# A change to a kernel

A Trainium2 kernel in raw Bass. Each change is traced through the code before it is run; then its result is given, and at the end why.

## The inputs

From the reference program:

~~~python
kernel_name = 'mk_audio_tower_d1_tok_audfeat1024_r4_31e672'
~~~

The reference program's inputs, by name, type and shape:

~~~text
x: float32 [32, 375, 80]
L0_tok_W1: float32 [640, 256]
L0_tok_b1: float32 [256]
L0_tok_W2: float32 [256, 256]
L0_tok_b2: float32 [256]
L0_tok_gamma: float32 [256]
L0_tok_beta: float32 [256]
L0_attn_kernel: float32 [3, 16, 256, 64]
L0_attn_WO: float32 [1, 1024, 256]
L0_ffn_shared_up: float32 [1, 256, 1024]
L0_ffn_shared_down: float32 [1, 1024, 256]
L0_ffn_routed_up: float32 [8, 256, 1024]
L0_ffn_routed_down: float32 [8, 1024, 256]
L0_ffn_router_w: float32 [256, 8]
~~~

## The kernel

This version passes the check below. Parts that the changes do not touch are left out, as marked.

~~~python
from contextlib import ExitStack
import concourse.bass as bass
from concourse import mybir
ALU = mybir.AluOpType
ACT = mybir.ActivationFunctionType
F32 = mybir.dt.float32
F32R = mybir.dt.float32r
I32 = mybir.dt.int32
U32 = mybir.dt.uint32
AX = mybir.AxisListType.X
P = 128
EPS = 1e-5
# ... lines 13 to 21 left out
def audio_tower_kernel(nc, x, W1, b1, W2, b2, gamma, beta, qkv_w, WO, sh_up, sh_down, rt_up, rt_down, router_w, out):
    B, L, D = x.shape
# ... lines 24 to 31 left out
    GB = 4
    NG = B // GB
    N = GB * TP
    NT = B * TP
# ... lines 36 to 38 left out
    F = sh_up.shape[2]
    FC = F // P
    E = rt_up.shape[0]
    ET = 256
    MAXT = -(-B * SL // ET)
# ... lines 44 to 46 left out
    ln_out = nc.dram_tensor("ln_out", (NG, P, 2, MC * N), F32).ap()
    slots = nc.dram_tensor("slots", (E * CAP, HD), F32).ap()
    base = nc.dram_tensor("base", (NG, TP, GB * HD), F32).ap()
    with ExitStack() as ctx:
# ... lines 51 to 57 left out
        wA = sb(ctx, "wA", [P, 2, 4096], F32R)
# ... lines 59 to 66 left out
        top_p = sb(ctx, "top_p", [TP, B, 2])
        slot = sb(ctx, "slot", [TP, 2, B], U32)
        tiles_i = sb(ctx, "tiles_i", [1, 2, E], I32)
        gcols = lambda g: bass.ds(g * N, N)
        with ExitStack() as c:
# ... lines 72 to 83 left out
            stats = sb(c, "stats", [P, MC, NG, 6])
# ... lines 85 to 113 left out
            def in_pairs(eng, step):
                with eng.Fori(0, NG // 2 - 1) as i:
                    step(i * 2, 0)
                    step(i * 2 + 1, 1)
                step(NG - 2, 0)
                step(NG - 1, 1, more=False)
            @block.sync
            def _(sp):
# ... lines 122 to 154 left out
                with sp.Fori(4, NG) as g:
# ... lines 156 to 158 left out
            def _(pool):
# ... lines 160 to 171 left out
                for t, w in ((0, wA), (1, wB)):
                    pool.wait_ge(attn_raw, 64 * (t + 1))
                    for q in range(4):
                        cols = slice(q * 1024, (q + 1) * 1024)
                        pool.tensor_tensor(w[:, HI, cols], raw_w[:, cols], zero_c[:, 0:1].broadcast_to([P, 1024]), ALU.add).then_inc(attn_hi, 1)
# ... lines 177 to 181 left out
            def _(pe):
                def turn(g, b):
                    if b == 0:
                        pe.wait_ge(x_in, (g + 1) * 32)
                    if b >= 2 or not (isinstance(g, int) and g == 0):
                        pe.wait_ge(grp_lo, g * GB + (b - 1))
                    for q in range(3):
                        ins = pe.transpose(tr_ps[0:KC[q], b % 2, q, 0:FG], frames[:, b, KO[q]:KO[q] + KC[q]],
                                           ident[0:FG, 0:FG])
                    ins.then_inc(turned, 1)
# ... lines 192 to 212 left out
                def step(g, par, more=True):
                    for m in range(MC):
                        layer1(g, par, m)
                        for b in range(2 * m, 2 * m + 2):
                            if more:
                                turn(g + 1, b)
                    layer2(g)
                pe.wait_ge(consts, 5)
                for b in range(GB):
                    turn(0, b)
# ... lines 223 to 255 left out
            def _(dve):
# ... lines 257 to 296 left out
                dve.wait_ge(bn_seen, NG * MC)
# ... lines 298 to 359 left out
        with ExitStack() as c:
# ... lines 361 to 397 left out
            def tiles(kind):
# ... lines 399 to 401 left out
                t += ["v20", "v21", "q5", "k5", "v22", "v23", "q6", "k6"] + ["router", "xt0", "xt1"] * behind
# ... lines 403 to 409 left out
            SERIES = {"start": ["mean1", "var1", "q0", "k0"], "drain": ["mean2", "var2", "router", "xt0", "xt1", "logits", "rank"]}
            SERIES.update({kind: tiles(kind) for kind in ("first", "middle", "last")})
            def number(g, tile, back=0):
                bank = bank_of(tile)
                series = {kind: [t for t in ts if bank_of(t) == bank] for kind, ts in SERIES.items()}
                size = {kind: len(ts) for kind, ts in series.items()}
                before = size["start"] + size["first"]
                if not isinstance(g, int):
                    return (g - 1) * size["middle"] + (before + series["middle"].index(tile) + 1 - back * size["middle"])
                g -= back
                if g < 0:
                    return series["start"].index(tile) + 1
                if g == 0:
                    return size["start"] + series["first"].index(tile) + 1
                if g < NG - 1:
                    return before + (g - 1) * size["middle"] + series["middle"].index(tile) + 1
                before += (NG - 2) * size["middle"]
                if g == NG - 1:
                    return before + series["last"].index(tile) + 1
                return before + size["last"] + series["drain"].index(tile) + 1
# ... lines 430 to 432 left out
            def begin(pe, g, tile):
                ge(pe, taken[bank_of(tile)], number(g, tile) - 1)
# ... lines 435 to 462 left out
            def logits_tile(pe, g, n):
                pe.wait_ge(taken[1], number(g, "router"))
# ... lines 465 to 481 left out
            def square(act, g, i, n):
                act.wait_ge(taken[1], number(g, "mean%d" % (i + 1)))
                ge(act, ln[i]["rstd"], n)
                act.activation(sq[i][:, :, :], dev[i][:, :, :], ACT.Square).then_inc(ln[i]["sq"], 1)
            def root(act, g, i, n):
                act.wait_ge(filled[0], number(g, "var%d" % (i + 1)))
                ge(act, ln[i]["scaled"], n)
                act.activation(var[i][:, :], pj_ps[:, 0, 0:N], ACT.Identity, bias=eps_c[:, :]).then_inc(taken[0], 1)
                act.wait_ge(taken[0], number(g, "var%d" % (i + 1)))
# ... lines 491 to 498 left out
            def hi(act, g, i, n):
                act.wait_ge(ln[i]["out"], n + 1)
                if i == 0:
                    for b in range(2):
                        if not (isinstance(g, int) and g < 0):
                            act.wait_ge(filled[b], number(g, "v3%d" % (2 + b)))
# ... lines 505 to 508 left out
            def take_rows(act, g, r, n):
                act.wait_ge(filled[0], number(g, "xt%d" % r))
# ... lines 511 to 517 left out
            def deviation(dve, g, i, n):
                dve.wait_ge(filled[1], number(g, "mean%d" % (i + 1)))
                ge(dve, ln[i]["lo"], n)
                if i == 1:
                    ge(dve, kept, n)
                    if not (isinstance(n, int) and n == 0):
                        dve.wait_ge(filled[0], number(g, "xt1", back=1))
# ... lines 525 to 537 left out
            def take_router(dve, g):
                dve.wait_ge(filled[1], number(g, "router"))
# ... lines 540 to 544 left out
            def route(dve, n, step, at=None):
# ... lines 546 to 550 left out
                elif step == "max":
                    done(dve.tensor_reduce(row_mx[:, :], ex[:, :, :], AX, ALU.max))
                elif step == "shift":
                    dve.tensor_tensor(ex[:, :, :], ex[:, :, :], wide(row_mx[:, :]), ALU.subtract
                                      ).then_inc(logits_shifted, 1)
                elif step == "sum":
                    dve.wait_ge(logits_exp, n + 1)
                    done(dve.tensor_reduce(row_sum[:, :], ex[:, :, :], AX, ALU.add))
                elif step == "recip":
                    done(dve.reciprocal(row_sum[:, :], row_sum[:, :]))
                elif step == "scale":
                    done(dve.tensor_tensor(ex[:, :, :], ex[:, :, :], wide(row_sum[:, :]), ALU.mult))
                elif step == "top":
# ... lines 564 to 567 left out
                elif step == "index":
# ... lines 569 to 572 left out
                elif step == "expert":
                    done(dve.tensor_copy(idx[:, :, :], top_i[:, :, 0:2]))
                elif step == "masks":
# ... lines 576 to 579 left out
                elif step == "both":
                    dve.tensor_tensor(both[:, :, :], mask[:, 0, :, :], mask[:, 1, :, :], ALU.add).then_inc(masks_done, 1)
                elif step == "rank":
                    ranks = at[:, 0:GB * E].rearrange("p (b e) -> p b e", e=E)
                    done(dve.tensor_tensor(rank[:, :, :], ranks, next_row[:, :].unsqueeze(1).broadcast_to(small), ALU.add))
                elif step == "pick":
# ... lines 586 to 588 left out
                elif step == "slots":
                    dve.tensor_reduce(slot_f[:, :, :], pick[:, :, :, :], AX, ALU.add).then_inc(slots_known, 1)
# ... lines 591 to 594 left out
            def take_ranks(dve, g, n):
                dve.wait_ge(filled[1], number(g, "rank"))
                route(dve, n, "rank", pj_ps[0:TP, 1, 0:(GB + 1) * E])
                dve.wait_ge(r_chain, n * R_STEPS + 10)
                dve.tensor_tensor(next_row[:, :], next_row[:, :], pj_ps[0:TP, 1, GB * E:(GB + 1) * E], ALU.add
                                  ).then_inc(taken[1], 1)
            def take_logits(dve, g, n):
                dve.wait_ge(filled[1], number(g, "logits"))
# ... lines 603 to 615 left out
            def keep(pool, n):
                pool.wait_ge(ln[1]["out"], n + 1)
                pool.tensor_tensor(hT[:, :, gcols(n)], hT[:, :, gcols(n)], dev[1][:, :, :], ALU.add).then_inc(kept, 1)
            def scatter(pool, n, i, rows_at):
                if i == 0:
                    pool.wait_ge(slots_set, n + 1)
                    pool.wait_ge(taken[0], rows_at)
                    pool.wait_ge(cleared, E * 16)
                    pool.sem_inc(sending, 1)
                b, k = divmod(i, 2)
                pool.indirect_dma_start(
                    out=slots, out_offset=bass.IndirectOffsetOnAxis(ap=slot_now[0:SL, k, b:b + 1], axis=0),
                    in_=x_rows[0:SL, b, :], in_offset=None).then_inc(scattered, 16)
# ... lines 629 to 635 left out
            def run(eng, start, group, drain):
                start()
                group(0, False, True)
                with eng.Fori(1, NG - 1) as g:
                    group(g, True, True)
                group(NG - 1, True, False)
                drain()
            @block.sync
            def _(sp):
# ... lines 645 to 648 left out
                sp.dma_start(raw2[:, 2048:4096].rearrange("p (c n) -> p c n", c=FC),
# ... lines 650 to 653 left out
                with sp.Fori(0, NG - 1) as g:
                    store_split(sp, g)
                sp.wait_ge(cleared, E * 16)
                sp.wait_ge(stored, (NG - 1) * 16)
                load_split(sp, 0)
            @block.tensor
            def _(pe):
# ... lines 661 to 671 left out
                def qk_tile(g, tile):
# ... lines 673 to 675 left out
                    for m in range(MC):
                        for wp, dp in PASSES:
                            at = m * 2048 + t * 1024 + j * P
                            ins = pe.matmul(pj_ps[:, t, 0:N], wA[:, wp, at:at + P], xg[:, dp, m, :],
# ... lines 680 to 682 left out
                def scores(g, u):
                    j, half = divmod(u, 2)
                    if not half:
                        for t in range(2):
                            pe.wait_ge(taken[t], number(g, "qk"[t] + str(j), back=0 if j else 1))
# ... lines 688 to 693 left out
                def turn(g, u):
                    ge(pe, turned_out, g * NU + u)
                    pe.wait_ge(scaled, g * NU + (u + 1))
                    for i in range(4):
                        ins = pe.transpose(t_ps[:, i * TP:(i + 1) * TP], prob[:, u % 4, i, :], ident[0:TP, 0:TP])
                    ins.then_inc(turned, 1)
                def values(g, u):
                    j, half = divmod(u, 2)
                    if u % 4 == 0:
                        for b in range(2, 4):
                            pe.wait_ge(taken[b % 2], number(g, "v%d%d" % (j // 2, b)))
# ... lines 705 to 723 left out
                def group(g, behind, ahead):
                    V = {0: "00 01", 1: "02 03", 3: "10 11", 5: "12 13", 7: "20 21", 9: "22 23", 11: "30 31", 12: "32 33"}
                    for s in range(NU):
# ... lines 727 to 735 left out
                        for lag, what in ((2, turn), (3, values)):
                            if s >= lag:
                                what(g, s - lag)
                            elif behind:
# ... lines 740 to 745 left out
                        elif s in (1, 3) and behind:
# ... lines 747 to 774 left out
                def drain():
                    g = NG - 1
                    turn(g, NU - 2)
                    values(g, NU - 3)
                    turn(g, NU - 1)
# ... lines 780 to 785 left out
            def _(act):
                def take(g, tile):
                    act.wait_ge(filled[0], number(g, tile))
# ... lines 789 to 820 left out
                def group(g, behind, ahead):
                    V = {0: "00", 1: "02", 3: "10", 5: "12", 7: "20", 9: "22", 11: "30", 12: "32"}
                    for s in range(NU):
# ... lines 824 to 835 left out
                        elif behind:
# ... lines 837 to 840 left out
                        elif behind:
# ... lines 842 to 862 left out
                        if not ahead and s >= 13:
                            shared_hi(s - 13)
                def shared_hi(q):
                    act.wait_ge(filled[1], number(NG - 1, "k7"))
                    act.wait_ge(raw2_in, 32)
                    cols = slice(q * 1024, (q + 1) * 1024)
                    act.activation(wA[:, HI, cols], raw2[:, cols], ACT.Copy).then_inc(sh_hi, 1)
                def start():
                    normalise_batch(0)
                    square(act, -1, 0, 0)
                    root(act, -1, 0, 0)
                    halve(act, 0, 0)
                    hi(act, -1, 0, 0)
                    act.wait_ge(ring_zero, 4)
                    take_q(-1, 0, 0)
                def drain():
# ... lines 879 to 888 stand in the diff
                def take(g, tile):
                    dve.wait_ge(filled[1], number(g, tile))
                def take_k(g, j, n):
                    take(g, "k%d" % j)
                    ge(dve, scores_done, n * NU + 2 * (j - 1))
                    for h in range(2):
                        rows = slice(h * DH, (h + 1) * DH)
                        ins = dve.tensor_copy(kB[rows, j % 2, :, h, :],
                                              pj_ps[rows, 1, 0:N].rearrange("p (b t) -> p b t", b=GB))
                    ins.then_inc(taken[1], 1)
                def take_v(g, tile):
                    jj, b = int(tile[1]), int(tile[2])
                    take(g, tile)
                    ge(dve, pv_done, g * NU + 4 * (jj - 1))
                    dve.tensor_copy(v_rows[:, jj % 2, b, :], pj_ps[0:TP, 1, 0:VW]).then_inc(taken[1], 1)
                def add(n):
                    dve.wait_ge(wo_done, n * NJ + NJ)
                    for m in range(MC):
                        ins = dve.tensor_tensor(hT[:, m, gcols(n)], hT[:, m, gcols(n)], y_ps[:, m, 0:N], ALU.add)
                    ins.then_inc(h_added, 1)
# ... lines 909 to 916 left out
                def total(g, u):
                    dve.wait_ge(exp_done, g * NU + (u + 1))
                    ge(dve, scaled, g * NU + (u - 1))
                    dve.tensor_reduce(sm[:, u % 2, :], prob[:, u % 4, :, 0:SL], AX, ALU.add).then_inc(sum_done, 1)
                    dve.wait_ge(sum_done, g * NU + (u + 1))
                    dve.reciprocal(rc[:, u % 2, :], sm[:, u % 2, :]).then_inc(recip_done, 1)
                def take_o(g, u):
# ... lines 924 to 926 left out
                    for h in range(2):
                        rows = slice(h * DH, (h + 1) * DH)
                        clips = slice(2 * half, 2 * half + 2)
                        ins = dve.tensor_tensor(oT[rows, j % 2, LO, clips, :], o4[rows, :, h, :],
                                                oT[rows, j % 2, HI, clips, :], ALU.subtract)
# ... lines 932 to 937 left out
                def group(g, behind, ahead):
                    V = {0: "01", 1: "03", 3: "11", 5: "13", 7: "21", 9: "23", 11: "31", 12: "33"}
                    for s in range(NU):
# ... lines 941 to 947 left out
                        elif behind:
# ... lines 949 to 957 left out
                        elif behind:
# ... lines 959 to 963 left out
                        if s == 3 and behind:
                            add(g - 1)
# ... lines 966 to 981 left out
                        if not ahead and s >= 14:
                            shared_lo(s - 14)
                def shared_lo(q):
                    dve.wait_ge(sh_hi, q + 1)
                    cols = slice(q * 1024, (q + 1) * 1024)
                    dve.tensor_tensor(wA[:, LO, cols], raw2[:, cols], wA[:, HI, cols], ALU.subtract)
                def start():
                    for e in range(E):
                        dve.memset(next_row[:, e:e + 1], float(e * CAP))
                        ins = dve.memset(numbers[:, e:e + 1], float(e))
                    ins.then_inc(numbers_set, 1)
                    dve.wait_ge(numbers_set, 1)
                    deviation(dve, -1, 0, 0)
                    normalise(dve, 0, 0)
                    lo(dve, 0, 0)
                    dve.wait_ge(ring_zero, 4)
                    take_k(-1, 0, 0)
                def drain():
# ... lines 1000 to 1010 stand in the diff
                def group(g, behind, ahead, scattering=True):
                    for u in range(NU):
                        pool.wait_ge(recip_done, g * NU + (u + 1))
                        p = prob[:, u % 4, :, 0:SL]
                        pool.tensor_tensor(p, p, rc[:, u % 2, :].unsqueeze(2).broadcast_to([TP, 4, SL]), ALU.mult
                                           ).then_inc(scaled, 1)
                        if ahead:
                            if u == 4:
                                newton(pool, 0, g + 1, 0)
                            if u == 8:
                                newton(pool, 0, g + 1, 1)
                        if behind:
                            if u == 6:
                                newton(pool, 1, g - 1, 0)
                            if u == 7:
# ... lines 1026 to 1028 left out
                        if scattering and u < 2 * GB:
                            scatter(pool, g - 2, u, number(g, "xt1", back=1))
                def start():
                    pool.memset(kB[:, :, :, :, :], 0.0).then_inc(ring_zero, 1)
                    pool.memset(prob[:, :, :, :], 0.0).then_inc(ring_zero, 1)
                    pool.memset(rw[:, :, :], 0.0).then_inc(ring_zero, 1)
                    pool.memset(zeros[:, :], 0.0).then_inc(ring_zero, 1)
                    pool.memset(before_w[:, :], 1.0).then_inc(ones_set, 1)
                    pool.memset(ones_w[:, :], 1.0).then_inc(tri_set, 1)
                    pool.wait_ge(ones_set, 1)
                    pool.affine_select(out=before_w[:, :], in_=before_w[:, :], compare_op=ALU.is_gt, fill=0.0, base=0,
                                       pattern=[[1, TP]], channel_multiplier=-1).then_inc(tri_set, 1)
                    newton(pool, 0, 0, 0)
                    newton(pool, 0, 0, 1)
                start()
                group(0, False, True, False)
                group(1, True, True, False)
# ... lines 1046 to 1053 stand in the diff
            YR = 8
            raw = sb(c, "raw", [P, 4096])
            limits = sb(c, "limits", [1, MAXT - 1])
            over = sb(c, "over", [1, E, MAXT - 1])
            tiles_f = sb(c, "tiles_f", [1, 2, E])
            rows_in = sb(c, "rows_in", [P, 2, HD])
            rx = sb(c, "rx", [P, 2, MC, ET], F32R)
            act_f = sb(c, "act_f", [P, 2, N])
            act_s = sb(c, "act_s", [P, 2, FC, N], F32R)
            bg = sb(c, "bg", [P, MC, N])
            b_rows = sb(c, "b_rows", [TP, GB, HD])
            rows_out = sb(c, "rows_out", [P, 2, HD])
            fin = sb(c, "fin", [TP, YR, HD])
            up_ps = ps(c, "up_ps", [P, 4, 512])
            dn_ps = ps(c, "dn_ps", [P, MC, 512])
# ... lines 1069 to 1078 left out
            bt_out = sem(c, "bt_out")
# ... lines 1080 to 1089 left out
            x_lo = sem(c, "rx_lo")
# ... lines 1091 to 1100 left out
            first = sem(c, "first")
            combined = sem(c, "combined")
            out_done = [sem(c, "out_done_%d" % h) for h in range(2)]
            block = c.enter_context(nc.Block())
            weights = (wB, wA)
            LN, LG = NG - 1, NG
            def tiles_before(eng, e):
                return eng.value_load(tiles_i[0:1, 1, bass.ds(e, 1)], min_val=0, max_val=2 * B * SL // ET + E)
            def tiles_of(eng, e):
                return eng.value_load(tiles_i[0:1, 0, bass.ds(e, 1)], min_val=1, max_val=MAXT), tiles_before(eng, e)
            def first_row(e, t):
                return nc.s_assert_within(e * CAP + t * ET, 0, E * CAP - ET,
                                          skip_runtime_bounds_check_because="an expert's tiles are among its slots")
            def y_ring(b, k):
                at = (2 * (b % YR) + k) * HD
# ... lines 1116 to 1123 stand in the diff
                def fetch(n, par, up, down):
                    w = weights[par]
                    pool.dma_start(raw[:, 0:2048].rearrange("p (c n) -> p c n", c=MC), up).then_inc(w_in, 16)
                    pool.dma_start(raw[:, 2048:4096].rearrange("p (c n) -> p c n", c=FC), down).then_inc(w_in, 16)
                    pool.wait_ge(w_in, n * 32)
                    if isinstance(n, int) and n == 1:
                        pool.wait_ge(dn_done, G1)
                    else:
                        pool.wait_ge(rdn_done, tiles_before(pool, n - 1))
                    for q in range(4):
                        cols = slice(q * 1024, (q + 1) * 1024)
                        pool.tensor_tensor(w[:, HI, cols], raw[:, cols], zero_c[:, 0:1].broadcast_to([P, 1024]), ALU.add
                                           ).then_inc(w_hi, 1)
                        pool.wait_ge(w_hi, (n - 1) * 4 + (q + 1))
                        ins = pool.tensor_tensor(w[:, LO, cols], raw[:, cols], w[:, HI, cols], ALU.subtract)
# ... lines 1139 to 1155 left out
                for b in range(B):
# ... lines 1157 to 1164 left out
            def _(sp):
                def store(g):
                    sp.wait_ge(bt_out, g * 2 + 2)
                    sp.dma_start(base[bass.ds(g, 1)].rearrange("o p n -> p (o n)"),
                                 b_rows[:, :, :].rearrange("p b n -> p (b n)")).then_inc(base_stored, 16)
                def load_base(g):
                    h = g % 2
                    sp.wait_ge(base_stored, (g + 1) * 16)
                    if g >= 2:
                        sp.wait_ge(out_done[h], g // 2 * 16)
                    sp.dma_start(fin[:, h * GB:(h + 1) * GB, :].rearrange("p b n -> p (b n)"),
                                 base[g]).then_inc(base_in[h], 16)
                def store_out(g):
                    h = g % 2
                    sp.wait_ge(combined, (g + 1) * GB)
                    rows = fin[0:SL, h * GB:(h + 1) * GB, :] if g + 1 < NG else b_rows[0:SL, :, :]
                    sp.dma_start(out[g * GB:(g + 1) * GB].rearrange("b s n -> s b n"), rows).then_inc(out_done[h], 16)
                sp.dma_start(raw[:, 0:2048].rearrange("p (c n) -> p c n", c=MC),
                             rt_up[0].rearrange("(c p) n -> p c n", p=P)).then_inc(w0_in, 16)
                sp.dma_start(raw[:, 2048:4096].rearrange("p (c n) -> p c n", c=FC),
                             rt_down[0].rearrange("(c p) n -> p c n", p=P)).then_inc(w0_in, 16)
                sp.wait_ge(up_done, FC)
                load_split(sp, 1)
                store_split(sp, LN)
                for g in range(2, G1 + 1):
                    sp.wait_ge(up_done, g * FC)
                    load_split(sp, g)
                    store(g - 2)
                sp.wait_ge(stored, NG * 16)
                sp.wait_ge(tiles_set, 1)
                sp.wait_ge(scattered, 2 * B * 16)
                with sp.Fori(0, E) as e:
                    n, t0 = tiles_of(sp, e)
                    with sp.Fori(0, n) as t:
                        sp.wait_ge(xt_done, t0 + t)
                        sp.dma_start(rows_in[:, :, :], slots[bass.ds(first_row(e, t), ET), :].rearrange("(p a) n -> p a n", a=2)
                                     ).then_inc(rows_loaded, 16)
                n, t0 = tiles_of(sp, E - 1)
                sp.wait_ge(xt_done, t0 + n)
                sp.wait_ge(y_stored, 16)
                sp.dma_start(rows_in[:, :, :], slots[0:ET, :].rearrange("(p a) n -> p a n", a=2)).then_inc(rows_loaded, 16)
                store(G1 - 1)
                load_base(0)
                load_base(1)
                sp.wait_ge(up_done, (G1 + 1) * FC)
# ... lines 1210 to 1227 stand in the diff
                    else:
                        load_base(6)
                        store_out(5)
                    if g + 1 < NG:
                        store(g)
                store_out(6)
                store_out(7)
                for h in range(2):
                    sp.wait_ge(out_done[h], NG // 2 * 16)
            @block.tensor
            def _(pe):
                def turn(g):
                    pe.wait_ge(summed, g + 1)
                    pe.wait_ge(bt_out, g * 2)
                    for r in range(2):
                        for q in range(2):
                            for m in range(MC):
                                b = 2 * r + q
                                ins = pe.transpose(tr_ps[0:TP, r, q * HD + m * P:q * HD + (m + 1) * P],
                                                   bg[:, m, b * TP:(b + 1) * TP], ident[:, :])
                        ins.then_inc(bt_done, 1)
                def up(w, g, fs=range(FC)):
                    if fs[0] == 0:
                        pe.wait_ge(sx_in, (g + 1) * 16)
                    for f in fs:
                        if f >= 4 or not (isinstance(g, int) and g == 0):
                            pe.wait_ge(gelu_done, g * FC + (f - 3))
                        k = 0
                        for m in range(MC):
                            for wp, dp in PASSES:
                                at = m * F + f * P
                                ins = pe.matmul(up_ps[:, f % 4, 0:N], w[:, wp, at:at + P], sx[:, dp, m, :],
                                                start=(k == 0), stop=(k == 5))
                                k += 1
                        ins.then_inc(up_done, 1)
                def down(w, g, fs=range(FC)):
                    if fs[0] == 0 and not (isinstance(g, int) and g == 0):
                        pe.wait_ge(summed, g)
                    for f in fs:
                        pe.wait_ge(act_lo, g * FC + (f + 1))
                        for m in range(MC):
                            for k, (wp, dp) in enumerate(PASSES):
                                at = 2048 + f * HD + m * P
                                ins = pe.matmul(dn_ps[:, m, 0:N], w[:, wp, at:at + P], act_s[:, dp, f, :],
                                                start=(f == 0 and k == 0), stop=(f == FC - 1 and k == 2))
                    if fs[-1] == FC - 1:
                        ins.then_inc(dn_done, 1)
                def turn_rows(n0):
                    pe.wait_ge(rows_loaded, n0 * 16 + 16)
                    for m in range(MC):
                        for a in range(2):
                            ins = pe.transpose(tr_ps[:, 0, (2 * m + a) * P:(2 * m + a + 1) * P],
                                               rows_in[:, a, m * P:(m + 1) * P], ident[:, :])
                    ins.then_inc(xt_done, 1)
                def tile(w, e, n0):
                    pe.wait_ge(w_split, e + 1)
                    pe.wait_ge(x_lo, n0 + 1)
                    for f in range(FC):
                        pe.wait_ge(rgelu_done, n0 * FC + (f - 3) if f >= 3 else n0 * FC)
                        k = 0
                        for m in range(MC):
                            for wp, dp in PASSES:
                                at = m * F + f * P
                                ins = pe.matmul(up_ps[:, f % 4, 0:ET], w[:, wp, at:at + P], rx[:, dp, m, :],
# ... lines 1292 to 1297 stand in the diff
                        k = 0
                        for f in range(FC):
                            if a == 0:
                                pe.wait_ge(ract_lo, n0 * FC + (f + 1))
                            for dp, wp in PASSES:
                                at = 2048 + f * HD
                                ins = pe.matmul(dn_ps[:, 0, a * HD:(a + 1) * HD], act_s[:, dp, f, a * P:(a + 1) * P],
                                                w[:, wp, at:at + HD], start=(k == 0), stop=(k == 3 * FC - 1))
                                k += 1
                    ins.then_inc(rdn_done, 1)
                mean_tile(pe, LG, 1, LN)
                up(wA, 0, range(0, 3))
                var_tile(pe, LG, 1, LN)
                up(wA, 0, range(3, FC))
                down(wA, 0, range(0, 5))
                router_tile(pe, LG, LN)
                rows_tile(pe, LG, 0, LN)
                rows_tile(pe, LG, 1, LN)
                down(wA, 0, range(5, FC))
                logits_tile(pe, LG, LN)
                up(wA, 1, range(0, 6))
                rank_tile(pe, LG, LN)
                up(wA, 1, range(6, FC))
                pe.wait_ge(taken[0], number(LG, "xt1"))
# ... lines 1322 to 1334 stand in the diff
                        e = i * 2 + par
                        n, t0 = tiles_of(pe, e)
                        with pe.Fori(0, n) as t:
                            tile(weights[par], e, t0 + t)
                pe.wait_ge(w_split, E + 1)
                n, t0 = tiles_of(pe, E - 1)
                pe.wait_ge(x_lo, t0 + n + 1)
                pe.wait_ge(y_out, t0 + n)
                up(wB, G1)
                down(wB, G1)
                with pe.Fori(G1 + 1, NG) as g:
                    up(wB, g)
                    turn(g - 1)
                    down(wB, g)
                turn(NG - 1)
            @block.scalar
            def _(act):
                def gelus(g, fs=range(FC)):
                    for f in fs:
                        act.wait_ge(up_done, g * FC + (f + 1))
                        if f >= 2 or not (isinstance(g, int) and g == 0):
                            act.wait_ge(act_lo, g * FC + (f - 1))
                        act.activation(act_f[:, f % 2, :], up_ps[:, f % 4, 0:N], ACT.Gelu).then_inc(gelu_done, 1)
                def take_rows_out(g):
                    act.wait_ge(base_stored, g * 16)
                    for r in range(2):
                        act.wait_ge(bt_done, g * 2 + (r + 1))
                        act.activation(b_rows[:, 2 * r:2 * r + 2, :].rearrange("p b n -> p (b n)"), tr_ps[0:TP, r, :], ACT.Copy
                                       ).then_inc(bt_out, 1)
                def take_x(n0):
                    act.wait_ge(xt_done, n0 + 1)
                    act.activation(rx[:, HI, :, :].rearrange("p m t -> p (m t)"), tr_ps[:, 0, :], ACT.Copy).then_inc(x_hi, 1)
                def w0_part(q):
                    cols = slice(q * 1024, (q + 1) * 1024)
                    act.activation(wB[:, HI, cols], raw[:, cols], ACT.Copy).then_inc(w0_hi, 1)
                square(act, LG, 1, LN)
                gelus(0, range(0, 3))
                root(act, LG, 1, LN)
                gelus(0, range(3, 5))
                halve(act, 1, LN)
                gelus(0, range(5, 6))
                hi(act, LG, 1, LN)
                gelus(0, range(6, FC))
                take_rows(act, LG, 0, LN)
                take_rows(act, LG, 1, LN)
                exp_logits(act, LN)
                gelus(1)
                take_rows_out(0)
# ... lines 1383 to 1396 stand in the diff
                        n0 = t0 + t
                        for f in range(FC):
                            act.wait_ge(rup_done, n0 * FC + (f + 1))
                            act.wait_ge(ract_lo, n0 * FC + (f - 1) if f >= 1 else n0 * FC)
                            act.activation(act_f[:, f % 2, 0:ET], up_ps[:, f % 4, 0:ET], ACT.Gelu).then_inc(rgelu_done, 1)
                        take_x(n0 + 1)
                        act.wait_ge(rdn_done, n0 + 1)
                        act.wait_ge(y_stored, n0 * 16)
                        act.activation(rows_out[:, :, :].rearrange("p a n -> p (a n)"), dn_ps[:, 0, :], ACT.Copy
                                       ).then_inc(y_out, 1)
                        act.wait_ge(y_out, n0 + 1)
                        act.dma_start(slots[bass.ds(first_row(e, t), ET), :].rearrange("(p a) n -> p a n", a=2),
                                      rows_out[:, :, :]).then_inc(y_stored, 16)
                gelus(G1)
                with act.Fori(G1 + 1, NG) as g:
                    gelus(g)
                    take_rows_out(g - 1)
                take_rows_out(NG - 1)
            @block.vector
            def _(dve):
                def split(g, f):
                    dve.wait_ge(gelu_done, g * FC + (f + 1))
                    dve.tensor_copy(act_s[:, HI, f, :], act_f[:, f % 2, :]).then_inc(act_hi, 1)
                    dve.wait_ge(act_hi, g * FC + (f + 1))
                    dve.tensor_tensor(act_s[:, LO, f, :], act_f[:, f % 2, :], act_s[:, HI, f, :], ALU.subtract
                                      ).then_inc(act_lo, 1)
                def add(g):
                    dve.wait_ge(dn_done, g + 1)
                    dve.wait_ge(bt_done, g * 2)
                    for m in range(MC):
                        ins = dve.tensor_tensor(bg[:, m, :], hT[:, m, gcols(g)], dn_ps[:, m, 0:N], ALU.add)
                    ins.then_inc(summed, 1)
                def combine(b):
                    q, f = divmod(b, YR)
                    if b // GB == NG - 1:
                        dve.wait_ge(bt_out, (NG - 1) * 2 + (b % GB) // 2 + 1)
                        acc = b_rows[0:SL, b % GB, :]
                    else:
                        if f % GB == 0:
                            dve.wait_ge(base_in[f // GB], q * 16 + 16)
                        acc = fin[0:SL, f, :]
                    dve.wait_ge(gathered[f], q * 32 + 32)
                    for k, done in ((0, first), (1, combined)):
                        p = top_p[0:SL, b, k:k + 1]
                        dve.scalar_tensor_tensor(out=acc, in0=y_ring(f, k), scalar=p, in1=acc,
                                                 op0=ALU.mult, op1=ALU.add).then_inc(done, 1)
                        if k == 0:
                            dve.wait_ge(first, b + 1)
                def take_x(n0):
                    dve.wait_ge(x_hi, n0 + 1)
                    dve.tensor_tensor(rx[:, LO, :, :].rearrange("p m t -> p (m t)"), tr_ps[:, 0, :],
                                      rx[:, HI, :, :].rearrange("p m t -> p (m t)"), ALU.subtract).then_inc(x_lo, 1)
# ... lines 1449 to 1452 left out
                def splits(g, fs=range(FC)):
                    for f in fs:
                        split(g, f)
                def count_tiles():
                    ch = Chain(dve, v_chain)
                    for k in range(MAXT - 1):
                        dve.memset(limits[:, k:k + 1], float(ET * (k + 1)))
                    for e in range(E):
                        ins = dve.tensor_scalar(tiles_f[:, 0, e:e + 1], next_row[0:1, e:e + 1], float(-e * CAP), None, ALU.add)
                    ch.then(ins)
                    wide = [1, E, MAXT - 1]
                    ch.then(dve.tensor_tensor(over[:, :, :], tiles_f[:, 0, :].unsqueeze(2).broadcast_to(wide),
                                              limits[:, :].unsqueeze(1).broadcast_to(wide), ALU.is_gt))
                    ch.then(dve.tensor_reduce(tiles_f[:, 0, :], over[:, :, :], AX, ALU.add))
                    ch.then(dve.tensor_scalar(tiles_f[:, 0, :], tiles_f[:, 0, :], 1.0, None, ALU.add))
                    ch.then(dve.memset(tiles_f[:, 1, :], 0.0))
                    for e in range(1, E):
                        ch.then(dve.tensor_tensor(tiles_f[:, 1, e:e + 1], tiles_f[:, 1, e - 1:e], tiles_f[:, 0, e - 1:e],
                                                  ALU.add))
                    dve.tensor_copy(tiles_i[:, :, :], tiles_f[:, :, :]).then_inc(tiles_set, 1)
                deviation(dve, LG, 1, LN)
                splits(0, range(0, 5))
                normalise(dve, 1, LN)
                splits(0, range(5, 6))
                lo(dve, 1, LN)
                splits(0, range(6, FC))
                take_router(dve, LG)
                add(0)
                take_logits(dve, LG, LN)
                for step in ("max", "shift", "sum", "recip", "scale", "top"):
                    route(dve, LN, step)
                splits(1, range(0, 1))
                route(dve, LN, "index")
                route(dve, LN, "expert")
                splits(1, range(1, 2))
                route(dve, LN, "masks")
                route(dve, LN, "both")
                splits(1, range(2, 4))
                take_ranks(dve, LG, LN)
                route(dve, LN, "pick")
                route(dve, LN, "slots")
                splits(1, range(4, FC))
# ... lines 1495 to 1510 stand in the diff
                        n0 = t0 + t
                        for f in range(FC):
                            dve.wait_ge(rgelu_done, n0 * FC + (f + 1))
                            if f == 0:
                                dve.wait_ge(rdn_done, n0)
                            dve.tensor_copy(act_s[:, HI, f, 0:ET], act_f[:, f % 2, 0:ET]).then_inc(ract_hi, 1)
                            dve.wait_ge(ract_hi, n0 * FC + (f + 1))
                            dve.tensor_tensor(act_s[:, LO, f, 0:ET], act_f[:, f % 2, 0:ET], act_s[:, HI, f, 0:ET],
                                              ALU.subtract).then_inc(ract_lo, 1)
                        take_x(n0 + 1)
                n, t0 = tiles_of(dve, E - 1)
# ... lines 1522 to 1538 stand in the diff
        "L0_ffn_router_w"]
def kernel(**inputs):
    import numpy as np
    import concourse.bacc as bacc
    from concourse.bass_utils import run_bass_kernel_spmd
    nc = bacc.Bacc("TRN2", target_bir_lowering=False, num_devices=1)
    arrays, args = {}, []
    for name in _INS:
        a = np.ascontiguousarray(inputs[name])
        arrays[f"in_{name}"] = a
        args.append(nc.dram_tensor(f"in_{name}", a.shape, mybir.dt.from_np(a.dtype), kind="ExternalInput").ap())
    shape = (inputs["x"].shape[0], 93, inputs["L0_tok_W2"].shape[1])
    args.append(nc.dram_tensor("out_0", shape, F32, kind="ExternalOutput").ap())
    audio_tower_kernel(nc, *args)
    r = run_bass_kernel_spmd(nc, [arrays], core_ids=[0])
    return r.results[0]["out_0"]
~~~

## The check

Each version is built for the chip and then run in the instruction-level simulator with its race detector on. The run must end, and the outputs must be finite and agree with the reference within bounds. A version can fail by a data race, a semaphore race, a deadlock, NaN or inf, wrong values, a read of memory that it has not written, or a refusal by the build. The simulator fills memory that was never written with NaN and refuses most reads of bytes that still belong to an earlier tile. The race detector takes semaphore waits and drains, with what follows from them, as order. Queue order serves between TensorE's matmuls and transposes, except in the row-tile case below; on another engine it does not order a compute instruction's write after an earlier compute instruction's read, whatever the distance. It also counts as data races, when nothing orders them, two engines on one PSUM bank and 32-partition quadrant, reads included; two matmuls from different row tiles of one tiling mode into one bank and quadrant; and two Pool instructions in which different Q7 cores both read or both write the same 16 partitions, the cores being counted from each operand's start partition. A wait on an engine's compute instruction covers its earlier compute instructions. Most reads of SBUF or PSUM bytes last written under another tensor's name are refused, padding included.

## Change 1, to the kernel above

~~~diff
--- before.py
+++ after.py
@@ -879,10 +879,10 @@
                     g = NG - 1
                     take_turned(g, NU - 2)
                     take_o(g, NU - 3)
+                    shared_hi(3)
                     take_turned(g, NU - 1)
                     take_o(g, NU - 2)
                     take_o(g, NU - 1)
-                    shared_hi(3)
                 run(act, start, group, drain)
             @block.vector
             def _(dve):
@@ -1000,11 +1000,11 @@
                     g = NG - 1
                     total(g, NU - 1)
                     take_o(g, NU - 3)
+                    shared_lo(2)
+                    shared_lo(3)
                     take_o(g, NU - 2)
                     take_o(g, NU - 1)
                     add(g)
-                    shared_lo(2)
-                    shared_lo(3)
                 run(dve, start, group, drain)
             @block.gpsimd
             def _(pool):
@@ -1046,8 +1046,6 @@
                 with pool.Fori(2, NG - 1) as g:
                     group(g, True, True)
                 group(NG - 1, True, False)
-                for i in range(2 * GB):
-                    scatter(pool, NG - 2, i, number(NG - 1, "xt1"))
         raw_sh.close()
         with ExitStack() as c:
             G1 = 3
@@ -1116,8 +1114,12 @@
                 return raw[0:SL, at:at + HD]
             @block.gpsimd
             def _(pool):
+                for i in range(2 * GB - 2):
+                    scatter(pool, LN - 1, i, number(LN, "xt1"))
                 newton(pool, 1, LN, 0)
                 newton(pool, 1, LN, 1)
+                for i in range(2 * GB - 2, 2 * GB):
+                    scatter(pool, LN - 1, i, number(LN, "xt1"))
                 keep(pool, LN)
                 for i in range(2 * GB):
                     scatter(pool, LN, i, number(LG, "xt1"))
@@ -1210,18 +1212,20 @@
                 load_split(sp, G1 + 1)
                 store(G1)
                 for g in range(G1 + 1, NG):
+                    if g == G1 + 2:
+                        store_out(1)
+                        load_base(3)
+                    elif g == G1 + 3:
+                        store_out(3)
                     if g + 1 < NG:
                         sp.wait_ge(up_done, (g + 1) * FC)
                         load_split(sp, g + 1)
                     if g == G1 + 1:
                         store_out(0)
                         load_base(2)
-                        store_out(1)
-                        load_base(3)
                     elif g == G1 + 2:
                         store_out(2)
                         load_base(4)
-                        store_out(3)
                     elif g == G1 + 3:
                         load_base(5)
                         store_out(4)
@@ -1292,6 +1296,7 @@
                                                 start=(k == 0), stop=(k == 5))
                                 k += 1
                         ins.then_inc(rup_done, 1)
+                    pe.wait_ge(bt_out, G1 * 2)
                     turn_rows(n0 + 1)
                     pe.wait_ge(y_out, n0)
                     for a in range(2):
@@ -1322,13 +1327,14 @@
                 pe.wait_ge(taken[1], number(LG, "rank"))
                 turn(0)
                 down(wA, 1)
-                for g in range(2, G1):
-                    up(wA, g)
-                    turn(g - 1)
-                    down(wA, g)
+                up(wA, 2)
+                turn(1)
+                down(wA, 2, range(0, 4))
+                pe.wait_ge(bt_out, 2 * 2)
+                turn_rows(0)
+                down(wA, 2, range(4, FC))
+                pe.wait_ge(x_lo, 1)
                 turn(G1 - 1)
-                pe.wait_ge(bt_out, G1 * 2)
-                turn_rows(0)
                 pe.wait_ge(tiles_set, 1)
                 with pe.Fori(0, E // 2) as i:
                     for par in range(2):
@@ -1383,14 +1389,13 @@
                 act.wait_ge(w0_in, 32)
                 w0_part(0)
                 w0_part(1)
-                for g in range(2, G1):
-                    gelus(g)
-                    take_rows_out(g - 1)
+                gelus(2)
+                take_rows_out(1)
+                take_x(0)
                 w0_part(2)
                 w0_part(3)
-                take_rows_out(G1 - 1)
+                take_rows_out(2)
                 act.wait_ge(tiles_set, 1)
-                take_x(0)
                 with act.Fori(0, E) as e:
                     n, t0 = tiles_of(act, e)
                     with act.Fori(0, n) as t:
@@ -1495,16 +1500,14 @@
                 add(1)
                 w0_part(0)
                 w0_part(1)
-                for g in range(2, G1):
-                    splits(g, range(0, 4))
-                    if g == 2:
-                        count_tiles()
-                    splits(g, range(4, FC))
-                    add(g)
+                splits(2, range(0, 4))
+                count_tiles()
+                splits(2, range(4, FC))
+                take_x(0)
                 w0_part(2)
                 w0_part(3)
+                add(2)
                 dve.wait_ge(tiles_set, 1)
-                take_x(0)
                 with dve.Fori(0, E) as e:
                     n, t0 = tiles_of(dve, e)
                     with dve.Fori(0, n) as t:
@@ -1522,17 +1525,14 @@
                 dve.wait_ge(rdn_done, t0 + n)
                 splits(G1)
                 add(G1)
-                clips = {G1 + 1: range(0, 8), G1 + 2: range(8, 16), G1 + 3: range(16, 20), G1 + 4: range(20, 24)}
+                clips = {G1 + 1: range(0, 6), G1 + 2: range(6, 14), G1 + 3: range(14, 20), G1 + 4: range(20, 24)}
                 for g in range(G1 + 1, NG):
                     for f in range(FC):
                         split(g, f)
                         for b in clips[g][f:f + 1]:
                             combine(b)
-                    if g == NG - 1:
-                        for b in range(24, 28):
-                            combine(b)
                     add(g)
-                for b in range(28, B):
+                for b in range(24, B):
                     combine(b)
 _INS = ["x", "L0_tok_W1", "L0_tok_b1", "L0_tok_W2", "L0_tok_b2", "L0_tok_gamma", "L0_tok_beta", "L0_attn_kernel",
         "L0_attn_WO", "L0_ffn_shared_up", "L0_ffn_shared_down", "L0_ffn_routed_up", "L0_ffn_routed_down",
~~~

### Trace

1. The hunks, in order:
 - ACT drain of block 2: `shared_hi(3)` moves ahead of `take_turned(g, NU - 1)`. Touches wA HI cols 3072:4096, `sh_hi`.
 - DVE drain: `shared_lo(2)`, `shared_lo(3)` move ahead of the last two `take_o` and `add`. Touches wA LO, raw2.
 - Pool: the eight scatters of group NG-2 move into block 3, six before the two newton calls and two after. Touches x_rows, slot_now, `scattered`, `sending`.
 - SP output loop: `store_out(1)`, `load_base(3)`, `store_out(3)` move one group later. Touches fin, `out_done`, `base_in`.
 - PE `tile`: new `pe.wait_ge(bt_out, G1 * 2)` before `turn_rows`.
 - PE: `turn_rows(0)` moves inside `down(wA, 2)`; `turn(2)` follows `x_lo`. Touches tr_ps.
 - ACT: `take_x(0)` moves before `w0_part(2)`. Touches rx HI, tr_ps bank 0.
 - DVE: `take_x(0)` comes before w0 parts 2 and 3, and `add(2)` after them.
 - DVE: clips become 0-5, 6-13, 14-19, 20-23; 24-31 follow the loop.

 Sizes: clips run to 32 with GB=4, so B=32 and NG=8; raw's 2048 columns over HD=256 give FC=8.

2. Can the drain of block 2 lock? DVE's `shared_lo(3)` waits `sh_hi` 4. ACT reaches that after `take_turned(NU-2)` and `take_o(NU-3)`. PE's drain supplies them with `turn(g, NU - 2)` and `values(g, NU - 3)`, and the DVE work those need (`total`, `take_o(NU-4)`) precedes the new spot. `shared_hi` waits only `filled[1]` at k7 and `raw2_in`, both met at s=13. No cycle. The columns stay disjoint from the other three parts.

3. Scatters of group 6. `scatter(pool, LN - 1, i, number(LN, "xt1"))` equals the old call, since LN-1 = NG-2. At i=0 it waits `slots_set` 7, `taken[0]` and `cleared`, all reached by block 2 work. x_rows and slot_now are still used by `scatter(pool, LN, ...)` in this block, so they outlive block 2. The new order 0-5, newton, newton, 6-7 keeps newton ahead of anything waiting for all eight. ACT reaches `take_rows(act, LG, 0, LN)` after halve and hi, which need newton but not scatters 6 and 7. The guard on x_rows inside `take_rows` is left out; the total counts are unchanged.

4. Does `turn_rows(0)` overwrite a bank still being read? It writes `tr_ps[:, 0, ...]`. `turn(1)` wrote it before; ACT's `take_rows_out(1)` reads it and raises `bt_out` to 4. PE waits `bt_out` 2*2, so the read has finished.

 ACT `take_x(0)` waits `xt_done` 1; DVE `take_x(0)` waits `x_hi` 1, so the two reads of bank 0 are ordered. PE then waits `x_lo` 1 before `turn(2)` writes banks 0 and 1. Meanwhile `down(wA, 2, range(4, FC))` goes to dn_ps only. Splitting `down` leaves start at f=0, stop at f=7, and `dn_done` at `fs[-1] == FC - 1`. The Trainium skill limits a first matmul's clear to its own bank and quadrants, so the transposes do not disturb dn_ps.

5. Is `rows_loaded` 16 reachable at that point? SP must pass `up_done` 24 (met by `up(wA, 2)`), `store(1)` (`bt_out` 4), `stored`, `tiles_set` and `scattered` 1024. `take_rows_out(1)` follows `gelus(2)`, whose f=7 needs `act_lo` 22, given by DVE after `count_tiles`, which needs no PE work. It also needs `base_stored` 16 from `store(0)`, issued at SP's g=2. The scatters need ranks and slots, all before `splits(1, range(4, FC))`. No link returns to PE's `turn_rows(0)`.

6. `turn(2)` needs `summed` 3, from DVE `add(2)`, now behind w0 parts 2 and 3. These need ACT's w0 parts, after `take_x(0)`, already served. `add(2)` waits `dn_done` 3 and `bt_done` 4: both come before `turn(2)` on PE. ACT `take_rows_out(2)` needs `base_stored` 32, from `store(1)`, issued ahead of the SP row loop. Then `bt_out` is 6.

7. First tile. `tile` waits `x_lo` 1, then writes up_ps; the last `gelus(2)` read is behind `act_lo` 24, awaited in `down`. dn_ps was last read by `add(2)`, covered by `summed` 3. ACT's overwrite of act_f follows `bt_done` 6, which follows `summed` 3, hence DVE's split reads. DVE's act_s rewrite follows `dn_done` 3.

 `turn_rows(1)` must not hit bank 0 while ACT still reads group 2: the `rgelu_done` waits ahead of it in `tile` already exclude that, since ACT's tile loop follows `take_rows_out(2)`; the added `bt_out` 6 repeats it, and ACT raises it before its tile loop, so it cannot stick. Later trips pass it at once; there `x_lo` n0+1 guards bank 0.

8. SP's second row load now may start earlier: `sp.wait_ge(xt_done, t0 + t)` at 1 still follows the transpose reading rows_in. `rows_loaded` rises one DMA at a time. The wait protecting raw before Pool's first fetch is in lines left out.

9. Output loop, g=4. DVE combines 0-5, with bases 0 and 1 loaded before the loop. SP: `up_done` 40, split 5, `store_out(0)` (`combined` 4), `load_base(2)`, `store(4)` waiting `bt_out` 10.

10. g=5: DVE combines 6-13; clip 12 at f=6 waits `base_in[1]` 32, i.e. `load_base(3)`, which now stands behind `store(4)`. Is that a cycle? `turn(4)` follows `up(5)`, whose f=7 needs gelu f=4 and so splits 0-2. ACT's gelu f=7 needs `act_lo` 46, splits 0-5; DVE has done splits 0-6 before clip 12. So `take_rows_out(4)` runs, `bt_out` reaches 10, and `store_out(1)` finds `combined` 8. No cycle.

 SP then sees `up_done` 48, loads split 6, takes `store_out(2)` at `combined` 12 (clip 11, f=5) and `load_base(4)` (`base_stored` 80).

11. g=6: clip 16 needs `load_base(4)`, already issued. `store(5)` needs `turn(5)` after `up(6)`, whose split is loaded. `store_out(3)` needs 16, met at f=1; then split 7, `load_base(5)`, and `store_out(4)` at 20, all six clips of this group.

 g=7: clip 20 needs `load_base(5)`. `store(6)` needs `turn(6)`; then `load_base(6)`, and `store_out(5)` at 24. Clip 24 waits `base_in[0]` 64, reachable. Clips 28-31 wait `bt_out` 15 and 16, after `add(7)`, which precedes them on DVE.

12. fin reuse: each `load_base(g)` waits `out_done[h]` at g//2*16. Each half's stores and loads alternate, so no two increments on one semaphore are both in flight. b_rows is refilled only after `base_stored`, and `store_out(7)` follows `combined` 32.

13. Weighing: every printed wait chain closes. The riskiest new access is `turn_rows(0)` and the following `turn(2)` sharing bank 0; `pe.wait_ge(bt_out, 2 * 2)`, `pe.wait_ge(x_lo, 1)` and the `bt_out` wait in `tile` close it. The remaining doubt lies in unseen guards for x_rows and raw. The forecast is a pass.

Verdict before the run: it passes the check (chance of passing: 82 in 100).

### Result

The version passed the check.

## Why change 1 passed

A near version deadlocked:

~~~text
DeadlockException: Deadlock detected!
simulate(): machine quiescent with 34 timeline(s) still parked — deadlock:
  core 0 I-2725: parked on SemWait { wait: SyncWait { sync_type: semaphore, id: 180, ant_name: Some("o_lo"), wait_mode: sem_ge_imm, wait_value: Some(127), wait_reg: None }, receive_overhead_ns: 29 }
  core 0 I-3531: parked on SemWait { wait: SyncWait { sync_type: semaphore, id: 178, ant_name: Some("pv_done"), wait_mode: sem_ge_imm, wait_value: Some(128), wait_reg: None }, receive_overhead_ns: 8 }
[cut]
~~~

From that version to this one:

~~~diff
--- before.py
+++ after.py
@@ -880,8 +880,8 @@
                     take_turned(g, NU - 2)
                     take_o(g, NU - 3)
+                    shared_hi(3)
                     take_turned(g, NU - 1)
                     take_o(g, NU - 2)
                     take_o(g, NU - 1)
-                    shared_hi(3)
                 run(act, start, group, drain)
             @block.vector
~~~

The riskiest place was the end of the attention drain. DVE now runs `shared_lo(2)` and `shared_lo(3)` before `take_o(g, NU - 2)`, and `shared_lo(3)` holds DVE at `sh_hi` 4. ACT supplies that count only through `shared_hi(3)`, so that call must not depend on DVE's later `take_o`. Here it stands straight after ACT's `take_o(g, NU - 3)`. It waits only for `k7` and `raw2_in`, so the cycle is cut.

In the near version ACT still ran it after `take_o(g, NU - 1)`. With NU=16 and NG=8, `pv_done` 128 is the last unit and `o_lo` 127 is unit 14, `NU - 2`.

The message prints no engine. Likely I-3531 is ACT's last `take_o` and I-2725 is PE, before it issues the last values. DVE's park on `sh_hi`, the third link, is not among the printed lines; it follows from the order of the code. So ACT waited for PE, PE for DVE, and DVE for ACT.

The kernel before the change was safe because both shared parts came last on their engines, behind every `take_o`. The deciding rule comes from the code, and the message fits it: each engine's stream stops at its wait, so one engine's early wait needs an equally early increment on the other.

On a chip. No chip run of this version is shown, and a pass in the simulator leaves that open.

The trace in hindsight. Step 2 decided it: ACT's new order feeds `sh_hi` 4 without DVE's last two `take_o`; it rested partly on left-out `take_o` and PE drain lines.

Step 10, "f=7 needs gelu f=4 and so splits 0-2": the wait is `gelu_done` 44, met by gelu f=3, which needs `act_lo` 42, splits 0-1. Its conclusion holds.

Step 12, "no two increments on one semaphore are both in flight": `store_out(5)` and `store_out(7)` both raise `out_done[1]` with no wait on it between them. Only the final wait at 64 follows, and it needs both.

The pass settles, for the simulator, the doubts in steps 3, 8 and 13 over unseen guards for x_rows and raw.

To carry over. When a wait is moved earlier in one engine's drain, check that the increment it needs stands, on the other engine, ahead of everything that depends on the work now behind that wait.
